# Staggered issue of the next tile's row gathers in the expert phase on the GpSimd queue

A Trainium2 kernel in raw Bass, reviewed for correctness before it was run.

## The reference

~~~python
import numpy as np
import jax
import jax.numpy as jnp
def _softmax(x, axis=-1):
    return jax.nn.softmax(x, axis=axis)
def _gelu(x):
    return jax.nn.gelu(x, approximate=True)
def _silu(x):
    return jax.nn.silu(x)
def _sigmoid(x):
    return jax.nn.sigmoid(x)
def _layernorm(x, axis=-1, eps=1e-05):
    m = jnp.mean(x, axis=axis, keepdims=True)
    v = jnp.var(x, axis=axis, keepdims=True)
    return (x - m) / jnp.sqrt(v + eps)
def _scatter_add(tgt, idx, src, axis=0):
    return tgt.at[idx].add(src)
def _segment_sum(src, seg, n):
    return jax.ops.segment_sum(src, seg, n)
kernel_name = 'mk_seq_preln_d1_jaxref_r4_629980'
def setup_inputs(seed: int=0):
    np.random.seed(seed)
    _w = jnp.asarray
    def _L0_attn_setup():
        import jax, jax.numpy as jnp
        import numpy as np
        HID = 512
        HEADS = 16
        HD = HID // HEADS
        EPS = 1e-06
        def _heads(x, b, s):
            return x.reshape(b, s, HEADS, HD).transpose(0, 2, 1, 3)
        key = jax.random.key(seed)
        ks = jax.random.split(key, 9)
        s = 1.0 / np.sqrt(HID)
        return {'hidden_states': jax.random.normal(ks[0], (4, 1024, HID), jnp.float32), 'q_w': jax.random.normal(ks[1], (HID, HID), jnp.float32) * s, 'q_b': jnp.zeros((HID,), jnp.float32), 'k_w': jax.random.normal(ks[2], (HID, HID), jnp.float32) * s, 'k_b': jnp.zeros((HID,), jnp.float32), 'v_w': jax.random.normal(ks[3], (HID, HID), jnp.float32) * s, 'v_b': jnp.zeros((HID,), jnp.float32), 'o_w': jax.random.normal(ks[4], (HID, HID), jnp.float32) * s, 'o_b': jnp.zeros((HID,), jnp.float32)}
    _L0_attn_in = _L0_attn_setup()
    def _L0_ffn_setup():
        import math
        import jax, jax.numpy as jnp
        import numpy as np
        NUM_EXPERTS = 8
        TOP_K = 2
        CAP_FACTOR = 1.25
        D_MODEL = 512
        D_HIDDEN = 2048
        B, S = (4, 512)
        key = jax.random.key(seed)
        ks = jax.random.split(key, 6)
        x = jax.random.normal(ks[0], (B, S, D_MODEL), dtype=jnp.float32)
        gating_w = jax.random.normal(ks[1], (D_MODEL, NUM_EXPERTS), dtype=jnp.float32) * (1.0 / math.sqrt(D_MODEL))
        w1 = jax.random.normal(ks[2], (NUM_EXPERTS, D_MODEL, D_HIDDEN), dtype=jnp.float32) * (1.0 / math.sqrt(D_MODEL))
        b1 = jnp.zeros((NUM_EXPERTS, D_HIDDEN), dtype=jnp.float32)
        w2 = jax.random.normal(ks[3], (NUM_EXPERTS, D_HIDDEN, D_MODEL), dtype=jnp.float32) * (1.0 / math.sqrt(D_HIDDEN))
        b2 = jnp.zeros((NUM_EXPERTS, D_MODEL), dtype=jnp.float32)
        return {'x': x, 'gating_w': gating_w, 'w1': w1, 'b1': b1, 'w2': w2, 'b2': b2}
    _L0_ffn_in = _L0_ffn_setup()
    _d = {'L0_attn_hidden_states': _L0_attn_in['hidden_states'], 'L0_attn_q_w': _L0_attn_in['q_w'], 'L0_attn_q_b': _L0_attn_in['q_b'], 'L0_attn_k_w': _L0_attn_in['k_w'], 'L0_attn_k_b': _L0_attn_in['k_b'], 'L0_attn_v_w': _L0_attn_in['v_w'], 'L0_attn_v_b': _L0_attn_in['v_b'], 'L0_attn_o_w': _L0_attn_in['o_w'], 'L0_attn_o_b': _L0_attn_in['o_b'], 'L0_ffn_gating_w': _L0_ffn_in['gating_w'], 'L0_ffn_w1': _L0_ffn_in['w1'], 'L0_ffn_b1': _L0_ffn_in['b1'], 'L0_ffn_w2': _L0_ffn_in['w2'], 'L0_ffn_b2': _L0_ffn_in['b2']}
    _x0 = _d['L0_attn_hidden_states']
    _d['L0_attn_hidden_states'] = jax.random.normal(jax.random.fold_in(jax.random.key(seed), 1), (4, 1024, 512), dtype=_x0.dtype)
    del _x0
    return _d
def reference(L0_attn_hidden_states, L0_attn_q_w, L0_attn_q_b, L0_attn_k_w, L0_attn_k_b, L0_attn_v_w, L0_attn_v_b, L0_attn_o_w, L0_attn_o_b, L0_ffn_gating_w, L0_ffn_w1, L0_ffn_b1, L0_ffn_w2, L0_ffn_b2):
    def _L0_attn_ref(hidden_states, q_w, q_b, k_w, k_b, v_w, v_b, o_w, o_b):
        import jax, jax.numpy as jnp
        import numpy as np
        HID = 512
        HEADS = 16
        HD = HID // HEADS
        EPS = 1e-06
        def _heads(x, b, s):
            return x.reshape(b, s, HEADS, HD).transpose(0, 2, 1, 3)
        b, s, _ = hidden_states.shape
        q = _heads(hidden_states @ q_w.T + q_b, b, s)
        k = _heads(hidden_states @ k_w.T + k_b, b, s)
        v = _heads(hidden_states @ v_w.T + v_b, b, s)
        qp = jax.nn.elu(q) + 1.0
        kp = jax.nn.elu(k) + 1.0
        kv = jnp.einsum('bhsd,bhse->bhde', kp, v)
        z = jnp.einsum('bhsd,bhd->bhs', qp, kp.sum(axis=2))[..., None]
        attn = jnp.einsum('bhsd,bhde->bhse', qp, kv) / (z + EPS)
        out = attn.transpose(0, 2, 1, 3).reshape(b, s, HID)
        return out @ o_w.T + o_b
    def _L0_ffn_ref(x, gating_w, w1, b1, w2, b2):
        import math
        import jax, jax.numpy as jnp
        import numpy as np
        NUM_EXPERTS = 8
        TOP_K = 2
        CAP_FACTOR = 1.25
        D_MODEL = 512
        D_HIDDEN = 2048
        B, S = (4, 512)
        b, s, d = x.shape
        x_flat = x.reshape(-1, d)
        T = x_flat.shape[0]
        num_items = T * TOP_K
        capacity = int(math.ceil(num_items / NUM_EXPERTS * CAP_FACTOR))
        gates = jax.nn.softmax(x_flat @ gating_w, axis=-1)
        topk_w, topk_idx = jax.lax.top_k(gates, TOP_K)
        norm_w = topk_w / (jnp.sum(topk_w, axis=-1, keepdims=True) + 1e-08)
        flat_e = topk_idx.reshape(-1)
        flat_t = jnp.repeat(jnp.arange(T, dtype=jnp.int32), TOP_K)
        flat_w = norm_w.reshape(-1)
        onehot = (flat_e[:, None] == jnp.arange(NUM_EXPERTS)[None, :]).astype(jnp.int32)
        pos_all = jnp.cumsum(onehot, axis=0) - 1
        position = jnp.take_along_axis(pos_all, flat_e[:, None].astype(jnp.int32), axis=1)[:, 0]
        valid = position < capacity
        pos_scatter = jnp.where(valid, position, capacity)
        buf = jnp.zeros((NUM_EXPERTS, capacity, d), dtype=x.dtype)
        buf = buf.at[flat_e, pos_scatter].set(x_flat[flat_t], mode='drop')
        h = jnp.maximum(jnp.einsum('ecd,edh->ech', buf, w1) + b1[:, None, :], 0.0)
        out_e = jnp.einsum('ech,ehd->ecd', h, w2) + b2[:, None, :]
        pos_gather = jnp.minimum(position, capacity - 1)
        gathered = out_e[flat_e, pos_gather]
        w_eff = jnp.where(valid, flat_w, 0.0)
        out_flat = jnp.zeros_like(x_flat).at[flat_t].add(gathered * w_eff[:, None])
        return out_flat.reshape(b, s, d)
    x = L0_attn_hidden_states
    x = x + _L0_attn_ref(_layernorm(x, axis=-1), L0_attn_q_w, L0_attn_q_b, L0_attn_k_w, L0_attn_k_b, L0_attn_v_w, L0_attn_v_b, L0_attn_o_w, L0_attn_o_b)
    x = x + _L0_ffn_ref(_layernorm(x, axis=-1), L0_ffn_gating_w, L0_ffn_w1, L0_ffn_b1, L0_ffn_w2, L0_ffn_b2)
    return x
_drawn_inputs = setup_inputs
def setup_inputs(seed=0):
    import zlib
    import numpy as np
    out = dict(_drawn_inputs(seed))
    spreads = {'L0_attn_q_b': (0.0, 0.685),
     'L0_attn_k_b': (0.0, 0.8),
     'L0_attn_v_b': (0.0, 0.1),
     'L0_attn_o_b': (0.0, 0.1),
     'L0_ffn_b1': (0.0, 0.1),
     'L0_ffn_b2': (0.0, 0.1)}
    factors = {'L0_attn_q_w': 3.376}
    for name, (base, spread) in spreads.items():
        noise = np.random.default_rng([zlib.crc32(name.encode()), seed]).standard_normal(out[name].shape)
        drawn = base * np.exp(spread * noise) if base else spread * noise
        out[name] = jnp.asarray(drawn.astype(out[name].dtype))
    for name, factor in factors.items():
        out[name] = (out[name] * factor).astype(out[name].dtype)
    return out
~~~

## The kernel before

This version passed the check below.

Parts that the change does not touch are left out, as marked.

~~~python
from contextlib import ExitStack
import concourse.bass as bass
from concourse import mybir
F32 = mybir.dt.float32
F32R = mybir.dt.float32r
I32 = mybir.dt.int32
ALU = mybir.AluOpType
ACT = mybir.ActivationFunctionType
AX = mybir.AxisListType
P = 128
HEAD_DIM = 32
LN_EPS = 1e-5
Z_EPS = 1e-6
W_EPS = 1e-8
CAPACITY_NUM, CAPACITY_DEN = 5, 4
TOP_K = 2
PAD = 1024
PAD_SLOTS = 512
def moe_block(nc, x_in, wq_t, bq, wk_t, bk, wv_t, bv, wo_t, bo, gate_w, w1, b1, w2, b2, out):
    B, S, D = x_in.shape
    E, _, HID = w1.shape
    T = B * S
    NT = S // P
    NTILES = B * NT
    KC = D // P
    G = KC
    HPG = P // HEAD_DIM
    CAP = T * TOP_K * CAPACITY_NUM // (E * CAPACITY_DEN)
    STRIDE = CAP + P
    SLOTS = E * STRIDE
    BT = 4
    TT = BT * P
    MC = HID // P
    PAIRS = MC // 2
    HB = S // 512
    R = NT * E
    TPE = 3
    XRING = 4
    RRING = 3
    QUADS = 4
    QSLOTS = 3
# ... lines 42 to 44 left out
    normed = nc.dram_tensor("normed", [T + PAD, D], F32).ap()
    normed_t = normed[0:T, :].rearrange("(b t p) d -> b t p d", b=B, p=P)
    normed_quads = normed.rearrange("t (b r) -> (t b) r", b=QUADS)
    QUAD = P // QUADS
    x_quads = nc.dram_tensor("x_quads", [NTILES, QUADS * P * P], F32).ap()
    a_quads = nc.dram_tensor("a_quads", [NTILES, QUADS * P * P], F32).ap()
    table = nc.dram_tensor("slot_table", [SLOTS + PAD_SLOTS, 2], F32).ap()
    ctx = ExitStack()
    with ctx:
        def sb(name, shape, dt=F32, scope=ctx):
            return scope.enter_context(nc.sbuf_tensor(name, shape, dt))
        def sem(name):
            return ctx.enter_context(nc.semaphore(name))
        low = [ctx.enter_context(nc.psum_tensor(f"bank{i}", [P, 512], F32)) for i in range(2)]
        pair_v = ctx.enter_context(nc.psum_tensor("pair_v", [P, 1024], F32))
        pair_o = ctx.enter_context(nc.psum_tensor("pair_o", [P, 1024], F32))
        high = [ctx.enter_context(nc.psum_tensor(f"bank{i}", [P, 512], F32)) for i in (6, 7)]
# ... lines 62 to 67 left out
        FOURS, EXTRA, BEFORE, PACKED, COUNT, THREES, WHOLE, FIRST, ALL, SHORT = range(10)
# ... lines 69 to 77 left out
        tab_s = sb("tab_s", [P, BT, 2])
        tab_q = sb("tab_q", [P, BT * QUADS])
        quad_rows = sb("quad_rows", [P, BT * QUADS], I32)
        quad_i = sb("quad_i", [P, 2], I32)
        quad_f = sb("quad_f", [P, 1])
# ... lines 83 to 85 left out
        DE = D + E
# ... lines 87 to 210 left out
        W = P + HPG
# ... lines 212 to 215 left out
        QC = HB * KC
        N_ATT = B * QC
        MATRICES = "vkqo"
        BY_FOURS = "vkqo"
        X_QUADS = 11
        A_QUADS = 21
        MATRIX_STEPS = (2, 2, 5, 8)
        STATS, NORM, TURN_X, VK, KV, QUERY = 0, 1, 2, 3, 4, 6
        RESIDUAL, NUM, TURN_A, OUT = 13, 13, 14, 15
        KVD = NT + KV
        ROUTE = NT + OUT
        STEPS = NTILES + OUT
        TAIL = NTILES + KV + 1
        FRESH = TAIL - OUT
        Z_MOVES = NTILES - NT
        GATES = 9
        GATE_STEPS = (GATES + 2, GATES + 3)
        LOGITS, GATE_VALUES, CHOICES, COUNTS, POSITIONS, RECORDS = ((0, 0, 1), (1, 1, 2), (1, 1, 3), (2, 2, 4), (2, 2, 5),
                                                                     (2, 2, 6))
        SCATTERS = ((3, 4, 5, 6), (2, 3, 4, 5))
        LANDED = (7, 6)
        EARLY_BATCHES = 2
        EARLY_TABLE = (EARLY_BATCHES - 1) * NT + ROUTE + LANDED[EARLY_BATCHES - 1]
        EARLY_GATHERS = {EARLY_TABLE + 2: (0, 1), EARLY_TABLE + 3: (2, 3)}
        EARLY_TURN = {EARLY_TABLE + 6: (0, 1), EARLY_TABLE + 7: (2, 3)}
        EARLY_LOADS = {NTILES + VK: 0, NTILES + VK + 3: 1, NTILES + VK + 6: 2, NTILES + VK + 9: 3}
# ... lines 242 to 265 left out
        def turned_rows(k):
            return xq[:].rearrange("p h (a k i) -> p k (h a) i", a=QUADS, k=KC)[:, k]
        def chunk(row, k):
            return row.rearrange("p (i k) -> p k i", k=KC)[:, k]
# ... lines 270 to 272 left out
        planned, plan_ready = n_("planned"), n_("plan_ready")
        def carry(eng):
            eng.sem_inc(carrier, 1)
        def tiles_of(eng, e):
            n = eng.value_load(plan[0:1, slice(e, e + 1) if isinstance(e, int) else bass.ds(e, 1)],
                               min_val=0, max_val=1024 * (TPE * E + 1) + 1023)
            return (n >> 4) & 3, (n >> 2) & 3, n & 3, n >> 10
        def threes_of(eng, e):
            n = eng.value_load(plan[0:1, bass.ds(e, 1)], min_val=0, max_val=1024 * (TPE * E + 1) + 1023)
            return (n >> 6) & 3, (n >> 8) & 3
        def matrix_half(m, half):
            return stage[:, m % 2, 1024 * half:1024 * (half + 1)].rearrange("p (c d) -> p c d", c=KC // 2)
        def alloc_b():
            names = {}
            def b(name, shape, dt=F32):
                names[name] = sb(name, shape, dt, pb)
            def raw(name, shape):
                with ExitStack() as over:
                    names[name] = sb(name, shape, F32, over)
            raw("w1_raw", [P, KC, HID])
            b("w1_lo", [P, KC, HID], F32R)
            b("w1_hi", [P, KC, HID], F32R)
            b("et_hi", [P, KC, TT], F32R)
            b("et_lo", [P, KC, TT], F32R)
            b("xg", [P, BT, D])
            b("h32", [P, 2, TT])
            b("h_hi", [P, 4, TT], F32R)
            b("h_lo", [P, 4, TT], F32R)
            raw("w2_raw", [P, MC, D])
            b("w2_lo", [P, MC, D], F32R)
            b("w2_hi", [P, MC, D], F32R)
            b("ys", [P, BT, D])
            b("xq", [P, BT, D])
            return names
        pa.close()
        nb = alloc_b()
        w1_hi, w1_lo, w2_hi, w2_lo = (nb[k] for k in ("w1_hi", "w1_lo", "w2_hi", "w2_lo"))
        w1_raw, w2_raw = nb["w1_raw"], nb["w2_raw"]
        xg, et_hi, et_lo, h32, h_hi, h_lo = (nb[k] for k in ("xg", "et_hi", "et_lo", "h32", "h_hi", "h_lo"))
        ys, xq = nb["ys"], nb["xq"]
        w1_landed = [n_(f"w1_landed{j}") for j in range(PAIRS)]
        w2_landed = [n_(f"w2_landed{j}") for j in range(PAIRS)]
        w1_split_hi, w1_ready = n_("w1_split_hi"), n_("w1_ready")
        w2_split_hi, w2_ready = n_("w2_split_hi"), n_("w2_ready")
        b1_landed, b1_copied = n_("b1_landed"), n_("b1_copied")
        b2_landed = n_("b2_landed")
        tabg_landed, tabs_copied = n_("tabg_landed"), n_("tabs_copied")
        tabq_landed, tabm_copied, quads_done = n_("tabq_landed"), n_("tabm_copied"), n_("quads_done")
        et_turned = n_("et_turned")
        gathered_rows = n_("gathered_rows")
        gathered = [n_(f"gathered{i}") for i in range(BT)]
        added = [n_(f"added{i}") for i in range(BT)]
        et_full, et_split_hi, et_ready = n_("et_full"), n_("et_split_hi"), n_("et_ready")
        h_full, h32_done, h_split_hi, h_ready = n_("h_full"), n_("h32_done"), n_("h_split_hi"), n_("h_ready")
        mm2_done, y_full = n_("mm2_done"), n_("y_full")
        y_set, y_done = n_("y_set"), n_("y_done")
        ctx.enter_context(pb)
        h_bank = bank[1:3]
        et_bank = bank[3:5]
        y_bank = [bank[i] for i in (0, 5, 6, 7)]
        LAG = 2
        TRIMMED = 14
        TURN_AT = {12 + h: h for h in range(BT)}
        EARLY_NEXT = 15
        W1_AT = {2 * j + 4: j for j in range(6)}
        W2_AT = {2 * j + 7: j for j in range(5)}
        Y_AT = {10 + h: h for h in range(BT)}
        Y_ORDER = (3, 0, 1, 2)
        block = ctx.enter_context(nc.Block())
        @block.sync
        def _(sp):
            def load_x(v):
                if v >= XRING:
                    sp.wait_ge(xn_done, v - XRING + 1)
                sp.dma_start(xb[:, v % XRING, :], xrows[v // NT, v % NT]).then_inc(x_landed[v % XRING], 16)
            def load_residual(v):
                if v >= RRING:
                    sp.wait_ge(x1_done, v - RRING + 1)
                sp.dma_start(xr[:, v % RRING, :], xrows[v // NT, v % NT]).then_inc(r_landed[v % RRING], 16)
            def x_done(v):
                return 16 * (v - X_QUADS + 1)
            def send_x(v):
                sp.wait_ge(xn_done, v + 1)
                sp.dma_start(x_quads[v].rearrange("(b p r) -> p b r", b=QUADS, p=P),
                             xn[:, v % 2, :].rearrange("p (b r) -> p b r", b=QUADS)).then_inc(x_sent, 16)
            def return_x(v):
                sp.wait_ge(x_sent, x_done(v))
                sp.dma_start(xn[:, v % 2, :], x_quads[v].rearrange("(p d) -> p d", p=P)).then_inc(x_back, 16)
            def send_a(v):
                sp.wait_ge(at_done, v + 1)
                sp.dma_start(a_quads[v].rearrange("(b p r) -> p b r", b=QUADS, p=P),
                             at[:, v % 2, :].rearrange("p (b r) -> p b r", b=QUADS)).then_inc(a_sent, 16)
            def return_a(v):
                sp.wait_ge(a_sent, 16 * (v + 1))
                sp.dma_start(at[:, v % 2, :], a_quads[v].rearrange("(p d) -> p d", p=P)).then_inc(a_back, 16)
            def load_half(m, w, half):
                by_fours = w.rearrange("(p c) d -> p c d", c=KC)[:, 2 * half:2 * half + 2, :]
                in_turn = w[256 * half:256 * (half + 1), :].rearrange("(c p) d -> p c d", p=P)
                sp.dma_start(matrix_half(m, half), by_fours if MATRICES[m] in BY_FOURS else in_turn) \
                    .then_inc(st_landed[2 * (m % 2) + half], 16)
            def load_matrix(m, w):
                if m >= 2:
                    sp.wait_ge(st_lo, 2 * (m - 1))
                for half in range(2):
                    load_half(m, w, half)
            def store_rows(v):
                sp.wait_ge(x1_done, v + 1)
                sp.dma_start(out_t[v // NT, v % NT], x1[:, v % 2, :]).then_inc(x1_stored[v % 2], 16)
            def store_normed(v):
                sp.wait_ge(x1n_done, v + 1)
                sp.dma_start(normed_t[v // NT, v % NT], x1n[:, v % 2, :]).then_inc(x1n_stored[v % 2], 16)
            def store_pads():
                sp.wait_ge(dconst_done, 3)
                zeros = zrow[:].unsqueeze(1).to_broadcast([P, PAD // P, D])
                sp.dma_start(normed[T:T + PAD, :].rearrange("(r p) d -> p r d", p=P), zeros).then_inc(zrow_stored, 16)
                sp.dma_start(out[T:T + PAD, :].rearrange("(r p) d -> p r d", p=P), zeros).then_inc(zrow_stored, 16)
                sp.dma_start(table[0:SLOTS, :].rearrange("(p s) c -> p s c", p=P), tabinit[:]).then_inc(tab_stored, 16)
                sp.dma_start(table[SLOTS:SLOTS + PAD_SLOTS, :].rearrange("(p s) c -> p s c", p=P), padinit[:]) \
                    .then_inc(tab_stored, 16)
            load_x(0)
            sp.dma_start(gw[:, :, 0:E], gate_w.rearrange("(p c) e -> p c e", c=KC)).then_inc(gw_landed, 16)
            load_half(0, wv_t, 0)
            load_x(1)
            load_half(0, wv_t, 1)
            load_matrix(1, wk_t)
            load_x(2)
# ... lines 399 to 406 left out
            def load_w1(e, j):
                w1v = w1[e] if isinstance(e, int) else w1[bass.ds(e, 1)].rearrange("a d h -> (a d) h")
                sp.dma_start(w1_raw[:, :, 256 * j:256 * (j + 1)],
                             w1v[:, 256 * j:256 * (j + 1)].rearrange("(p c) h -> p c h", c=KC)) \
                    .then_inc(w1_landed[j], 16)
            def load_w2(e, j):
                w2v = w2[e] if isinstance(e, int) else w2[bass.ds(e, 1)].rearrange("a h d -> (a h) d")
                sp.dma_start(w2_raw[:, 2 * j:2 * j + 2, :],
                             w2v[256 * j:256 * (j + 1), :].rearrange("(c p) d -> p c d", p=P)) \
                    .then_inc(w2_landed[j], 16)
            def load_b2(e):
                b2v = b2[e:e + 1, :] if isinstance(e, int) else b2[bass.ds(e, 1), :]
                sp.dma_start(b2_cur[:], b2v.rearrange("a d -> (a d)").partition_broadcast(P)).then_inc(b2_landed, 16)
            for t in range(1, STEPS):
# ... lines 421 to 465 left out
            with sp.Fori(0, E - 1) as e:
                _, _, extra, before = tiles_of(sp, e)
                g = before + extra
                for s in range(1, MC + LAG, 2):
                    if s < MC:
                        sp.wait_ge(h_full, MC * g + s + 1)
                        carry(sp)
                        load_w1(e + 1, s // 2)
                    if s > LAG:
                        sp.wait_ge(mm2_done, MC * g + s - LAG + 1 + 4)
                        carry(sp)
                        load_w2(e + 1, s // 2 - 1)
                sp.wait_ge(y_set, BT * (g + 1))
                carry(sp)
                load_b2(e + 1)
        @block.gpsimd
        def _(pool):
            nc.gpsimd.memset(ident[:], 0.0).then_inc(const_set, 1)
            nc.gpsimd.memset(headmask[:], 1.0).then_inc(const_set, 1)
            nc.gpsimd.memset(upper[:], 1.0).then_inc(const_set, 1)
            nc.gpsimd.memset(nhalf[:], -0.5).then_inc(const_set, 1)
            nc.gpsimd.iota(tabinit_i[:], [[1, SLOTS // P]], base=0, channel_multiplier=SLOTS // P).then_inc(ids_done, 1)
            nc.gpsimd.iota(tok_id[:], [[P, T // P]], base=0, channel_multiplier=1).then_inc(ids_done, 1)
            nc.gpsimd.iota(ei[:], [[1, E]], base=0, channel_multiplier=0).then_inc(ids_done, 1)
            nc.gpsimd.iota(padinit_i[:], [[1, PAD_SLOTS // P]], base=0, channel_multiplier=PAD_SLOTS // P).then_inc(ids_done, 1)
            nc.gpsimd.iota(grid_i[:, 0], [[0, E], [1, TPE]], base=0, channel_multiplier=0).then_inc(ids_done, 1)
            nc.gpsimd.iota(grid_i[:, 1], [[STRIDE, E], [3 * P, TPE]], base=0, channel_multiplier=0).then_inc(ids_done, 1)
            nc.gpsimd.iota(quad_i[:, 0:1], [[0, 1]], base=0, channel_multiplier=1).then_inc(ids_done, 1)
            nc.gpsimd.memset(rows[:, E, :, 0:1], SLOTS).then_inc(const_set, 1)
            nc.gpsimd.memset(rows[:, E, :, 1:2], SLOTS + 3 * P).then_inc(const_set, 1)
            pool.wait_ge(const_set, 6)
            nc.gpsimd.affine_select(out=ident[:], in_=ident[:], compare_op=ALU.not_equal, fill=1.0, base=0,
                                    pattern=[[-1, P]], channel_multiplier=1).then_inc(const_done, 1)
            nc.gpsimd.affine_select(out=headmask[:], in_=headmask[:], compare_op=ALU.is_ge, fill=0.0, base=0,
                                    pattern=[[-HEAD_DIM, HPG], [0, HEAD_DIM]], channel_multiplier=1).then_inc(mask_cut, 1)
            nc.gpsimd.affine_select(out=upper[:], in_=upper[:], compare_op=ALU.is_ge, fill=0.0, base=-1,
                                    pattern=[[1, P]], channel_multiplier=-1).then_inc(const_done, 1)
            pool.wait_ge(mask_cut, 1)
            nc.gpsimd.affine_select(out=headmask[:], in_=headmask[:], compare_op=ALU.is_ge, fill=0.0,
                                    base=HEAD_DIM - 1, pattern=[[HEAD_DIM, HPG], [0, HEAD_DIM]],
                                    channel_multiplier=-1).then_inc(const_done, 1)
            def norm_scale(v, done, var, tmp_, out_, step_done, ready):
                pool.wait_ge(done, v + 1)
                nc.gpsimd.tensor_scalar(tmp_, var, LN_EPS, None, ALU.add).then_inc(step_done, 1)
                pool.wait_ge(step_done, v + 1)
                nc.gpsimd.tensor_tensor(out_, tmp_, nhalf[:], ALU.pow).then_inc(ready, 1)
                pool.wait_ge(ready, v + 1)
            def load_table(e, t):
                at_ = (slice(e, e + 1) if isinstance(e, int) else bass.ds(e, 1),
                       slice(t, t + 1) if isinstance(t, int) else bass.ds(t, 1))
                first = pool.value_load(rows[0:1, at_[0], at_[1], 0], min_val=0, max_val=SLOTS + PAD_SLOTS - 3 * P)
                last = pool.value_load(rows[0:1, at_[0], at_[1], 1], min_val=0, max_val=SLOTS + PAD_SLOTS - P)
                carry(pool)
                nc.gpsimd.dma_start(tab_g[:, 0:3, :], table[bass.ds(first, 3 * P), :].rearrange("(h p) c -> p h c", p=P)) \
                    .then_inc(tabg_landed, 16)
                nc.gpsimd.dma_start(tab_g[:, 3, :], table[bass.ds(last, P), :]).then_inc(tabg_landed, 16)
                with nc.allow_non_contiguous_dma(reason="row numbers, by quadrant"):
                    for b in range(QUADS):
                        quad = slice(QUAD * b, QUAD * (b + 1))
                        nc.gpsimd.dma_start(
                            tab_q[quad, 0:3 * QUADS],
                            table[bass.ds(first, 3 * P), 0:1].rearrange("(q i) c -> i (q c)", i=QUAD)) \
                            .then_inc(tabq_landed, 16)
                        nc.gpsimd.dma_start(
                            tab_q[quad, 3 * QUADS:4 * QUADS],
                            table[bass.ds(last, P), 0:1].rearrange("(q i) c -> i (q c)", i=QUAD)) \
                            .then_inc(tabq_landed, 16)
            def gather_second():
                pool.wait_ge(tabg_landed, 64)
                pool.wait_ge(et_full, KC + 1)
                for h in range(BT):
                    nc.gpsimd.indirect_dma_start(
                        out=xg[:, h, :], out_offset=None, in_=normed,
                        in_offset=bass.IndirectOffsetOnAxis(ap=tab_g[:, h, 0:1].bitcast(I32), axis=0),
                    ).then_inc(gathered_rows, 16)
            def gather_next(g):
                pool.wait_ge(tabq_landed, 128 * (g + 1))
                pool.wait_ge(et_turned, BT * g)
                carry(pool)
                nc.gpsimd.tensor_scalar(quad_rows[:], tab_q[:].bitcast(I32), float(QUADS), quad_f[:], ALU.mult, ALU.add) \
                    .then_inc(quads_done, 1)
                pool.wait_ge(quads_done, g)
                carry(pool)
                for h in range(BT):
                    for a in range(QUADS):
                        nc.gpsimd.indirect_dma_start(
                            out=xg[:, h, P * a:P * (a + 1)], out_offset=None, in_=normed_quads,
                            in_offset=bass.IndirectOffsetOnAxis(ap=quad_rows[:, QUADS * h + a:QUADS * h + a + 1], axis=0),
                        ).then_inc(gathered[h], 16)
            def keep_first():
                pool.wait_ge(gathered_rows, 16 * BT)
                nc.gpsimd.tensor_copy(tab_s[:], tab_g[:]).then_inc(tabs_copied, 1)
                pool.wait_ge(tabs_copied, 1)
            def hold_table(g):
                pool.wait_ge(tabg_landed, 32 * (g + 1))
                carry(pool)
                nc.gpsimd.tensor_copy(tab_m[:], tab_g[:]).then_inc(tabm_copied, 1)
                pool.wait_ge(tabm_copied, g)
                carry(pool)
            def keep_table(g):
                for h in range(BT):
                    pool.wait_ge(added[h], 16 * g)
                carry(pool)
                nc.gpsimd.tensor_copy(tab_s[:], tab_m[:]).then_inc(tabs_copied, 1)
                pool.wait_ge(tabs_copied, g + 1)
                carry(pool)
            def add_previous(g):
                for i, h in enumerate(Y_ORDER):
                    pool.wait_ge(y_done, BT * g + i + 1)
                    carry(pool)
                    nc.gpsimd.indirect_dma_start(
                        out=out, out_offset=bass.IndirectOffsetOnAxis(ap=tab_s[:, h, 0:1].bitcast(I32), axis=0),
                        in_=ys[:, h, :], in_offset=None, compute_op=ALU.add, bounds_check=T - 1, oob_is_err=False,
                    ).then_inc(added[h], 16)
            def scatter(b, part):
                pool.wait_ge(rec_done, b + 1)
                c, first = part // 2, NT // 2 * (part % 2)
                for i in range(first, first + NT // 2):
                    nc.gpsimd.indirect_dma_start(
                        out=table, out_offset=bass.IndirectOffsetOnAxis(ap=slot_i[:, b % 2, c, i:i + 1], axis=0),
                        in_=rec[:, b % 2, c, i, :], in_offset=None, bounds_check=SLOTS - 1, oob_is_err=False,
                    ).then_inc(scattered[(NT * c + i) % 4], 16)
            def scatter_landed(b):
                for q in range(4):
                    pool.wait_ge(scattered[q], 16 * (TOP_K * NT // 4) * (b + 1))
                pool.sem_inc(recs_free, 1)
            def norm_scale_2(v, part):
                one = slice(v, v + 1)
                pool.wait_ge(mv2_done, v + 1)
                nc.gpsimd.tensor_scalar(ve2[:, one], mv2[:, v, 1:2], part, LN_EPS, ALU.mult, ALU.add).then_inc(ve2_done, 1)
                pool.wait_ge(ve2_done, v + 1)
                nc.gpsimd.tensor_tensor(rstd2[:, one], ve2[:, one], nhalf[:], ALU.pow).then_inc(rstd2_done, 1)
                pool.wait_ge(rstd2_done, v + 1)
                nc.gpsimd.tensor_scalar(shift2[:, one], mv2[:, v, 0:1], rstd2[:, one], -1.0, ALU.mult, ALU.mult) \
                    .then_inc(shift2_done, 1)
            def mean_2(v):
                pool.wait_ge(x1_done, v + 1)
                nc.gpsimd.tensor_scalar(mv2[:, v, 0:1], sum2[:, v:v + 1], 1.0 / D, None, ALU.mult).then_inc(mean2_done, 1)
            for t in range(STEPS):
                if t - OUT in range(0, FRESH):
                    norm_scale_2(t - OUT, 1.0)
                if t - OUT - 1 in range(FRESH, NTILES):
                    norm_scale_2(t - OUT - 1, 1.0 / D)
                if t - OUT in range(FRESH, NTILES):
                    mean_2(t - OUT)
                v = tile_at(t, RESIDUAL)
                if v is not None:
                    if v == 0:
                        pool.wait_ge(small_landed, 80)
                    pool.wait_ge(r_landed[v % RRING], 16 * (v // RRING + 1))
                    nc.gpsimd.tensor_tensor(xr[:, v % RRING, :], xr[:, v % RRING, :], bob[:], ALU.add) \
                        .then_inc(bo_added, 1)
                v = tile_at(t, STATS)
                if v is not None:
                    one = slice(v, v + 1)
                    norm_scale(v, mv_done, mv[:, v, 1:2], ve[:, one], rstd[:, one], ve_done, rstd_done)
                    nc.gpsimd.tensor_tensor(std[:, one], ve[:, one], rstd[:, one], ALU.mult).then_inc(std_done, 1)
                for b in range(EARLY_BATCHES):
                    for part in range(4):
                        if t == NT * b + ROUTE + SCATTERS[b][part]:
                            if b == 0 and part == 0:
                                pool.wait_ge(tab_stored, 32)
                            scatter(b, part)
                for b in range(EARLY_BATCHES):
                    if t == NT * b + ROUTE + LANDED[b]:
                        scatter_landed(b)
                if t == EARLY_TABLE:
                    nc.gpsimd.dma_start(tab_g[:], table[0:TT, :].rearrange("(h p) c -> p h c", p=P)).then_inc(tabg_landed, 32)
                if t == EARLY_TABLE + 2:
                    for i in range(2):
                        pool.wait_ge(x1n_stored[i], 16 * (EARLY_BATCHES * NT // 2))
                    pool.wait_ge(xg_cleared, 1)
                    pool.wait_ge(tabg_landed, 32)
                if t in EARLY_GATHERS:
                    for h in EARLY_GATHERS[t]:
                        nc.gpsimd.indirect_dma_start(
                            out=xg[:, h, :], out_offset=None, in_=normed[0:EARLY_BATCHES * S, :],
                            in_offset=bass.IndirectOffsetOnAxis(ap=tab_g[:, h, 0:1].bitcast(I32), axis=0),
                            bounds_check=EARLY_BATCHES * S - 1, oob_is_err=False,
                        ).then_inc(gathered_rows, 16)
                if t == EARLY_TABLE + 5:
                    keep_first()
            norm_scale_2(NTILES - 1, 1.0 / D)
            for b in range(EARLY_BATCHES, B):
                for part in range(4):
                    scatter(b, part)
                scatter_landed(b)
            for i in range(2):
                pool.wait_ge(x1n_stored[i], 16 * (NTILES // 2))
                pool.wait_ge(x1_stored[i], 16 * (NTILES // 2))
            pool.wait_ge(zrow_stored, 32)
            pool.wait_ge(plan_ready, 1)
            load_table(0, 0)
            gather_second()
            hold_table(1)
            pool.wait_ge(gathered_rows, 32 * BT)
            pool.wait_ge(et_full, 2 * KC + 1)
            def tile(g, e, t):
                load_table(e, t)
                add_previous(g)
                gather_next(g)
                keep_table(g)
                hold_table(g + 1)
            def expert(e):
                _, _, extra, before = tiles_of(pool, e)
                with pool.Fori(0, TPE - 1) as t:
                    with pool.If(t < extra):
                        tile(before + t, e, t + 1)
                tile(before + extra, e + 1, 0)
            with pool.Fori(0, E) as e:
                expert(e)
            _, _, extra, before = tiles_of(pool, E - 1)
            add_previous(before + extra + 1)
            for h in range(BT):
                pool.wait_ge(gathered[h], 64 * (before + extra))
                pool.wait_ge(added[h], 16 * (before + extra + 1))
        @block.scalar
        def _(act):
            def matrix_hi(m, half):
                act.wait_ge(st_landed[2 * (m % 2) + half], 16 * (m // 2 + 1))
                nc.scalar.activation(whi[MATRICES[m]][:, 2 * half:2 * half + 2, 0:D], matrix_half(m, half), ACT.Copy) \
                    .then_inc(st_hi, 1)
            act.sem_inc(h32_done, 2)
            def split_hi(src, dst, done):
                nc.scalar.activation(dst, src[:].rearrange("p (c t) -> p c t", c=KC), ACT.Copy).then_inc(done, 1)
            def w1_split(e, j):
                act.wait_ge(w1_landed[j], 16 * e + 16)
                nc.scalar.activation(w1_hi[:, :, 256 * j:256 * (j + 1)], w1_raw[:, :, 256 * j:256 * (j + 1)], ACT.Copy) \
                    .then_inc(w1_split_hi, 1)
            def w2_split(e, j):
                act.wait_ge(w2_landed[j], 16 * e + 16)
                nc.scalar.activation(w2_hi[:, 2 * j:2 * j + 2, :], w2_raw[:, 2 * j:2 * j + 2, :], ACT.Copy) \
                    .then_inc(w2_split_hi, 1)
            def rows_hi(g, k):
                if isinstance(g, int):
                    act.wait_ge(et_full, KC * g + k + 2)
                    src = h_bank[k % 2] if g == 0 else et_bank[k % 2]
                    nc.scalar.activation(et_hi[:, k, :], src[:], ACT.Copy).then_inc(et_split_hi, 1)
                else:
                    act.wait_ge(et_turned, BT * g)
                    nc.scalar.activation(quad_tokens(et_hi[:, k, :]), turned_rows(k), ACT.Copy).then_inc(et_split_hi, 1)
            def y_bias(e, g, h):
                if h == 0:
                    act.wait_ge(b2_landed, 16 * e + 16)
                    act.wait_ge(tabs_copied, g + 1)
                nc.scalar.activation(ys[:, h, :], b2_cur[:], ACT.Copy, scale=tab_s[:, h, 1:2]).then_inc(y_set, 1)
            def b1_load(e, before):
                src = b1_all[:, e, :] if isinstance(e, int) else b1_all[:, bass.ds(e, 1), :].rearrange("p a c -> p (a c)")
                act.wait_ge(h32_done, MC * before + 2)
                carry(act)
                nc.scalar.activation(b1_cur[:], src, ACT.Copy).then_inc(b1_copied, 1)
                act.wait_ge(b1_copied, e + 1)
                carry(act)
            def relu(g, mm):
                act.wait_ge(h_full, MC * g + mm + 1)
                act.wait_ge(h_ready, MC * g + mm + 1)
                nc.scalar.activation(h32[:, mm % 2, :], h_bank[mm % 2][:], ACT.Relu, bias=b1_cur[:, mm:mm + 1]) \
                    .then_inc(h32_done, 1)
            def tile(e, g, final, last):
                split = final and not last
                for mm in range(4, MC):
                    relu(g, mm)
                    if split and mm in W1_AT:
                        w1_split(e + 1, W1_AT[mm])
# ... lines 730 to 734 left out
            def tile_end(e, g, split, last):
                if last:
                    return
                act.wait_ge(h_full, MC * (g + 1))
                rows_hi(g + 1, 0)
                rows_hi(g + 1, 1)
# ... lines 741 to 778 left out
            for t in range(STEPS):
# ... lines 780 to 830 left out
                if t == EARLY_TABLE + 1:
                    act.wait_ge(q_full, N_ATT)
                    act.wait_ge(kvd_done, 2 * B)
                    nc.scalar.activation(xg[:], zrow[:].unsqueeze(1).to_broadcast([P, BT, D]), ACT.Copy).then_inc(xg_cleared, 1)
                v = tile_at(t, VK)
                if v is not None:
# ... lines 837 to 901 left out
        def _(dve):
# ... lines 903 to 950 left out
            def next_turned(g, h):
                dve.wait_ge(gathered[h], 64 * g)
                ve_.transpose(xq[:, h, :].rearrange("p (a k i) -> p a k i", a=QUADS, k=KC),
                              xg[:, h, :].rearrange("p (a i k) -> p a k i", a=QUADS, k=KC)).then_inc(et_turned, 1)
            def rows_lo(g, k):
                dve.wait_ge(et_split_hi, KC * g + k + 1)
# ... lines 957 to 1013 left out
            def quads_turned(dst, src):
                return ve_.transpose(dst.rearrange("p (k i a) -> p k a i", k=KC, a=QUADS),
                                     src.rearrange("p (a j k) -> p k a j", a=QUADS, k=KC))
            def normalize_x(v):
                dve.wait_ge(rstd_done, v + 1)
# ... lines 1019 to 1116 left out
            PARTS = (6, 6, 8, 6, 6)
# ... lines 1118 to 1124 left out
            def col(c):
                return m[:, c, :]
            def wide(ap):
                return ap.unsqueeze(2).to_broadcast([P, NT, E])
            efw = ef[:].unsqueeze(1).to_broadcast([P, NT, E])
            def route_logits(b):
# ... lines 1131 to 1397 left out
        def _(pe):
# ... lines 1399 to 1425 left out
            def second_turned(g, k0):
# ... lines 1427 to 1429 left out
                for k in (k0, k0 + 1):
                    for h in range(BT):
                        ins = nc.tensor.transpose(et_bank[k % 2][:, P * h:P * (h + 1)], chunk(xg[:, h, :], k), ident[:])
                    ins.then_inc(et_full, 1)
            def rows_turned_early(k):
# ... lines 1435 to 1440 left out
                for h in range(BT):
                    ins = nc.tensor.transpose(h_bank[k % 2][:, P * h:P * (h + 1)], chunk(xg[:, h, :], k), ident[:])
                ins.then_inc(et_full, 1)
            def first_layer(e, g, s, cols_, begun=None):
# ... lines 1445 to 1450 left out
                product(h_bank[s % 2][:, 0:cols_], lambda k: (w1_hi[:, k, cols], w1_lo[:, k, cols]),
                        lambda k: (et_hi[:, k, 0:cols_], et_lo[:, k, 0:cols_]), KC, begun=begun).then_inc(h_full, 1)
            def hidden_ready(e, g, n):
                if n % 2 == 0:
# ... lines 1455 to 1686 left out
_INS = ["hidden_states", "q_w", "q_b", "k_w", "k_b", "v_w", "v_b", "o_w", "o_b"]
_FFN = ["gating_w", "w1", "b1", "w2", "b2"]
def kernel(**inputs):
# ... lines 1690 to 1695 left out
    for name in [f"L0_attn_{n}" for n in _INS] + [f"L0_ffn_{n}" for n in _FFN]:
# ... lines 1697 to 1701 left out
        args.append(nc.dram_tensor(f"{name}_dram", a.shape, _mybir.dt.from_np(a.dtype), kind="ExternalInput").ap())
    x = inputs["L0_attn_hidden_states"]
    b, s, d = x.shape
    out = nc.dram_tensor("out_dram", (b * s + PAD, d), _mybir.dt.float32, kind="ExternalOutput").ap()
# ... lines 1706 to 1709 left out
~~~

## The change

The four 128-row blocks of the next expert tile were all gathered in one burst of sixteen indirect DMAs. The change splits `gather_next` into `quad_table`, which builds the row numbers, and `gather_block(h)`, which fetches one block. Block 0 still goes out at once, and blocks 1 to 3 are held until the first layer of the current tile has reached steps 6, 8 and 10. This spreads the gather traffic between the weight loads and brings `keep_table` forward, while each block should still arrive before VectorE turns it at steps 12 to 15.

~~~diff
--- before.py
+++ after.py
@@ -333,8 +333,9 @@
         LAG = 2
         TRIMMED = 14
         TURN_AT = {12 + h: h for h in range(BT)}
         EARLY_NEXT = 15
+        GATHER_AT = {1: 6, 2: 8, 3: 10}
         W1_AT = {2 * j + 4: j for j in range(6)}
         W2_AT = {2 * j + 7: j for j in range(5)}
         Y_AT = {10 + h: h for h in range(BT)}
         Y_ORDER = (3, 0, 1, 2)
@@ -537,22 +538,22 @@
                     nc.gpsimd.indirect_dma_start(
                         out=xg[:, h, :], out_offset=None, in_=normed,
                         in_offset=bass.IndirectOffsetOnAxis(ap=tab_g[:, h, 0:1].bitcast(I32), axis=0),
                     ).then_inc(gathered_rows, 16)
-            def gather_next(g):
+            def quad_table(g):
                 pool.wait_ge(tabq_landed, 128 * (g + 1))
                 pool.wait_ge(et_turned, BT * g)
                 carry(pool)
                 nc.gpsimd.tensor_scalar(quad_rows[:], tab_q[:].bitcast(I32), float(QUADS), quad_f[:], ALU.mult, ALU.add) \
                     .then_inc(quads_done, 1)
                 pool.wait_ge(quads_done, g)
                 carry(pool)
-                for h in range(BT):
-                    for a in range(QUADS):
-                        nc.gpsimd.indirect_dma_start(
-                            out=xg[:, h, P * a:P * (a + 1)], out_offset=None, in_=normed_quads,
-                            in_offset=bass.IndirectOffsetOnAxis(ap=quad_rows[:, QUADS * h + a:QUADS * h + a + 1], axis=0),
-                        ).then_inc(gathered[h], 16)
+            def gather_block(h):
+                for a in range(QUADS):
+                    nc.gpsimd.indirect_dma_start(
+                        out=xg[:, h, P * a:P * (a + 1)], out_offset=None, in_=normed_quads,
+                        in_offset=bass.IndirectOffsetOnAxis(ap=quad_rows[:, QUADS * h + a:QUADS * h + a + 1], axis=0),
+                    ).then_inc(gathered[h], 16)
             def keep_first():
                 pool.wait_ge(gathered_rows, 16 * BT)
                 nc.gpsimd.tensor_copy(tab_s[:], tab_g[:]).then_inc(tabs_copied, 1)
                 pool.wait_ge(tabs_copied, 1)
@@ -662,10 +663,15 @@
             pool.wait_ge(et_full, 2 * KC + 1)
             def tile(g, e, t):
                 load_table(e, t)
                 add_previous(g)
-                gather_next(g)
+                quad_table(g)
+                gather_block(0)
                 keep_table(g)
+                for h in range(1, BT):
+                    pool.wait_ge(h_full, MC * g + GATHER_AT[h])
+                    carry(pool)
+                    gather_block(h)
                 hold_table(g + 1)
             def expert(e):
                 _, _, extra, before = tiles_of(pool, e)
                 with pool.Fori(0, TPE - 1) as t:
~~~

## The check

The check is the build for the chip, then a run in the instruction-level simulator with its race detector on. The run must end, and the outputs must be finite and agree with the reference within bounds. The ways it can end:

A. it passes
B. a data race: two accesses to the same memory (SBUF, PSUM or DRAM) that nothing orders, a PSUM bank conflict among them
C. a semaphore race: a wait that different increments can meet, or an increment or clear that is not ordered with a wait and can change what the wait sees
D. deadlock or hang: instructions wait on each other for ever, whether the build finds the cycle, the simulator stops, or the run times out
E. NaN or inf turns up in an output or on the way
F. wrong values: finite, but they differ from the reference by more than the check allows
G. a read of memory that was never written or still holds another tile's data, or an access out of bounds
H. the build refuses the kernel: no space, an operand or instruction that the hardware rules do not allow, or a check of the builder such as low-precision accumulation
I. the chip stops the program with an error

## The review, before the run

**Deadlock on the new waits (riskiest).** GpSimd now stops at `pool.wait_ge(h_full, MC * g + GATHER_AT[h])`.

- The visible waits fix the count. `relu` waits for `MC * g + mm + 1` and `tile_end` waits for `MC * (g + 1)` before it splits tile g+1. So `h_full` stands at MC*g when tile g's first layer starts, and step s raises it to MC*g + s + 1.
- With MC = 16 and g = 1 the thresholds are 22, 24 and 26, met by steps 5, 7 and 9 of tile 1.
- Loop tiles run from g = 1: `load_table(0, 0)` supplies the first 128 of `tabq_landed`, and `quad_table(1)` wants 256. They end at `before + extra` of the last expert. TensorE runs every one of those tiles, so each threshold is reached.

The next question is whether steps 0 to 9 of tile g need anything GpSimd does after these waits.

- Tile g's rows were gathered in GpSimd's tile g-1, and tile 1's by `gather_second` before the loop.
- ACT's `y_bias(e, g, 0)` sits at step 10 and needs `tabs_copied >= g + 1`, which `keep_table(g)` supplies. `keep_table(g)` comes before the first new wait.
- `add_previous(g)`, which releases `ys`, is also still ahead.
- Besides blocks 1 to 3, after the waits come `hold_table(g + 1)` and the next tile call, which begins with `load_table`. `hold_table(g + 1)` feeds `tab_m` for tile g+1, and the next `load_table` feeds `tab_g` and `tab_q` for tile g+2.
- `next_turned(g, h)` waits for `gathered[h]` at `TURN_AT` steps 12 to 15. Blocks 1, 2 and 3 are released by steps 5, 7 and 9, so a late block can stall VectorE but cannot close a cycle.

**Counts on `gathered[h]`.** Each block still issues four DMAs of 16, so 64 per tile. `dve.wait_ge(gathered[h], 64 * g)` and the closing wait of `64 * (before + extra)` both match. Each wait asks for the full total, so no partial DMA count can satisfy it.

**`xg` reused.** `quad_table` keeps `pool.wait_ge(et_turned, BT * g)` ahead of all four blocks. The new waits follow it on the same in-order queue, so blocks 1 to 3 cannot pass it. The reader waits for the block's own semaphore.

**`quad_rows` reused.** Blocks 1 to 3 now read it much later. The next write, in `quad_table(g + 1)`, first waits for `et_turned >= BT * (g + 1)`. That needs all four `next_turned(g, h)`, each behind `gathered[h] >= 64 * g`. All sixteen gathers have therefore landed before the offsets change.

**`tab_q`, `tab_g`, `tab_m`, `tab_s`.**
- `tab_q` is consumed in `quad_table`, which waits for `quads_done` before moving on. The next `load_table` comes after that.
- `hold_table(g + 1)` waits for `32 * (g + 2)`: the early load plus g + 1 table loads. It moves later but still precedes the next overwrite of `tab_g`.
- `keep_table(g)` reads `tab_m` and waits for its copy before `hold_table(g + 1)` rewrites it.
- `tab_s` is overwritten only after `added[h] >= 16 * g` for every h, as before.

**Semaphore races.** `h_full` is incremented by TensorE's first-layer products, which complete in order. ACT and SP already wait on it with the same kind of expression. The new waits are monotone `>=` tests, and no clear appears. Each is followed by `carry(pool)`, as elsewhere in the dynamic loops.

**Build.** `MC * g + constant` has the same form as `BT * g + i + 1`, already used on this queue. `GATHER_AT` has keys 1, 2 and 3, exactly `range(1, BT)`. The change adds no buffer, semaphore or new kind of operand. It adds three register expressions to each of the two copies of `tile`, so register pressure is a small residual risk.

**Numerics and uninitialised reads.** The same rows reach the same destinations, with no change of dtype or arithmetic. VectorE reads a block only after all four of its column pieces have arrived.

**Least trusted place.** The `h_full` waits against the hidden TensorE and VectorE loops: a turn placed before step 10 would close a cycle. `TURN_AT` and the visible waits argue against it.

Chances: A 0.88, B 0.03, C 0.02, D 0.04, E 0.005, F 0.01, G 0.005, H 0.01, I 0.00.

Forecast: A

## The result

The version passed the check. It also gave the right result on a Trainium2 chip.

## Why

**The evidence.** The version before the change passed the check, and so did this one, which also gave the right result on a Trainium2 chip. No run with a single wait moved or removed is shown, so each slip below is marked "not run".

**No cycle through `h_full`.** In GpSimd's `tile`, `load_table`, `add_previous(g)`, `quad_table(g)`, `gather_block(0)` and `keep_table(g)` come first. Then comes `pool.wait_ge(h_full, MC * g + GATHER_AT[h])` for blocks 1 to 3, then `hold_table(g + 1)`.

`MC` is 2048 / 128 = 16. ACT's `act.wait_ge(h_full, MC * g + mm + 1)` shows that step `mm` of tile g brings the count to 16g + mm + 1. For g = 1 the waits are 22, 24 and 26, met at steps 5, 7 and 9. VectorE's `next_turned(g, h)` waits for `gathered[h]`, and `TURN_AT` names steps 13, 14 and 15 for those blocks. Each release is some steps earlier than its use.

A threshold of 17 for a block would have needed the first step of tile g+1 (not run). That step needs the rows of tile g+1, and ACT's `rows_hi(g + 1, k)` splits them only after `et_turned` reaches `BT * (g + 1)`. The count includes the turn of the block still held back, so the ring closes.

**`keep_table(g)` ahead of the new waits.** `y_bias` waits for `tabs_copied` of g + 1, and `Y_AT` starts at step 10. The copy into `tab_s` stands ahead of all of tile g's new waits. If it stood behind a wait that needs a step later than the one where ACT stops for it, ACT could hold up the first layer that GpSimd waits for (not run).

**`xg`.** `pool.wait_ge(et_turned, BT * g)` stays in `quad_table`, ahead of all four blocks on one queue. `rows_hi(g + 1, k)` reads what `next_turned(g, h)` wrote and waits for `BT * (g + 1)`. So, from g = 2 on, `BT * g` means that the preceding contents of `xg` have been used.

**`quad_rows`.** Blocks 1 to 3 now read their row numbers much later than before. The table is rewritten only in `quad_table(g + 1)`, behind `et_turned` of `BT * (g + 1)`. That needs all four `next_turned(g, h)`, each behind `dve.wait_ge(gathered[h], 64 * g)`. All sixteen gathers have landed by then. The `quads_done` wait still separates the table's write from every block that reads it.

**Counts.** Four DMAs of 16 give 64 per block and tile, matching `64 * g` and the closing `64 * (before + extra)`. No DMA of the next tile can add to `gathered[h]` before VectorE's wait has passed, by the same `et_turned` chain. `hold_table(g + 1)` asks for 32 * (g + 2): 32 from the early load, 32 from `load_table(0, 0)`, and 32 from each of g loop loads.

**Last tile.** The final loop call has g = `before + extra` for the last expert. Its waits need steps of that same tile and of no later one, and the closing `gathered` wait collects its gathers.

**Not settled.** The loops of TensorE and VectorE, with VectorE's use of `TURN_AT`, and the increments that start `et_turned` and `y_done` off, are in lines left out above. How far the thresholds could rise before the ring closes is therefore not known. Nothing printed shows a gain in speed either.

## On a chip

This version gave the right result on a Trainium2 chip, but the simulator pass alone leaves open orderings that depend on the chip's timing. The GPSIMD Engine Reference of the Trainium skill says that consecutive Pool instructions do not wait for each other's cores, and the code answers that with the `quads_done` wait before any gather reads `quad_rows`. Other routings, with other values of `extra`, are not run.

## The review in hindsight

The forecast of A was right. What decided it was turning the new thresholds into steps: "With MC = 16 and g = 1 the thresholds are 22, 24 and 26, met by steps 5, 7 and 9 of tile 1." The review then asked whether those steps need anything that GpSimd does after the waits. Finding `keep_table(g)` ahead of them, and behind them blocks 1 to 3, `hold_table(g + 1)` and the next tile call, closed the main path to a deadlock. Following `quad_rows` to its next write was the other needed step, since its reads now happen much later.

One sentence is too broad: "a turn placed before step 10 would close a cycle". Step 10 concerns only block 3. Block 0 has no new wait, and blocks 1 and 2 are released by counts of 6 and 8. How early a turn must be also depends on how far the first layer can run while VectorE is stopped, which the review did not work out. The claim that `BT * (g + 1)` needs all four turns of tile g was stated without the supporting line, `act.wait_ge(et_turned, BT * g)` in `rows_hi`, called with g + 1. Neither point changes the forecast.

## What to carry to other kernels

When a producer is held back behind a consumer's progress count, turn the threshold into a step of the consumer and list what that queue still owes to the steps up to it. Move everything those steps need ahead of the new wait. Here even `keep_table(g)`, which by `Y_AT` ACT needs only from step 10 on, stands ahead of it. When DMAs are spread over a longer time, follow their offset table and destination to the next write of each, and check that a wait for the full completion count lies between.
